# Gated state update, then self-attention, cross-attention and feed-forward layer

A Trainium2 kernel in raw Bass, and a series of changes to it. Each change is traced through the code, then its result is given.

The kernel runs a gated state update two batches at a time, then three phases over eight batches: self-attention `A1`, cross-attention `A2` and the feed-forward `FFN`. Operands are split into a rounded high part and a low remainder, and `product` adds three matmuls per term on TensorE. In `attention` the eight head pairs pass through a pipeline: TensorE makes scores, transposes and weighted values, ScalarE the exponentials and high parts, VectorE the maxima, reciprocals, low parts and normalisation, and GpSimd the bias, the inverse deviation and the split of the result. Buffers such as `p`, `pTh`, `negmax`, `expsum` and `rsw` hold two pairs, and layer normalisation for the next trip is threaded into the loop. Counting semaphores, one per step and phase, order the engines, while SP loads inputs and weights and stores results.

## The inputs

The reference program's inputs, by name, type and shape:

~~~text
x: float32 [8, 256, 256]
ctx_768: float32 [8, 120, 192]
L0_xattn_W_proj: float32 [192, 256]
L0_xattn_b_proj: float32 [256]
L0_xattn_g_state: float32 [256]
L0_xattn_beta_state: float32 [256]
L0_xattn_g_input: float32 [256]
L0_xattn_beta_input: float32 [256]
L0_xattn_g_out: float32 [256]
L0_xattn_beta_out: float32 [256]
L0_xattn_W_u: float32 [512, 256]
L0_xattn_b_u: float32 [256]
L0_xattn_W_r: float32 [512, 256]
L0_xattn_b_r: float32 [256]
L0_xattn_W_n: float32 [512, 256]
L0_xattn_b_n: float32 [256]
L1_xattn_ln1_g: float32 [256]
L1_xattn_ln1_b: float32 [256]
L1_xattn_a1_Wq: float32 [256, 1024]
L1_xattn_a1_Wk: float32 [256, 1024]
L1_xattn_a1_Wv: float32 [256, 1024]
L1_xattn_a1_Wo: float32 [1024, 256]
L1_xattn_a1_bo: float32 [256]
L1_xattn_ln2_g: float32 [256]
L1_xattn_ln2_b: float32 [256]
L1_xattn_a2_Wq: float32 [256, 1024]
L1_xattn_a2_Wk: float32 [192, 1024]
L1_xattn_a2_Wv: float32 [192, 1024]
L1_xattn_a2_Wo: float32 [1024, 256]
L1_xattn_a2_bo: float32 [256]
L1_xattn_ln3_g: float32 [256]
L1_xattn_ln3_b: float32 [256]
L1_xattn_ff_Wp: float32 [256, 2048]
L1_xattn_ff_bp: float32 [2048]
L1_xattn_ff_Wo: float32 [1024, 256]
L1_xattn_ff_bo: float32 [256]
~~~

## The kernel

This version passes the check below. Parts that the changes do not touch are left out, as marked.

~~~python
from collections import namedtuple
from contextlib import ExitStack
import concourse.bass as bass
from concourse import mybir
F32 = mybir.dt.float32
F32R = mybir.dt.float32r
ALU = mybir.AluOpType
ACT = mybir.ActivationFunctionType
AX = mybir.AxisListType
B, S, D = 8, 256, 256
SC, DC = 120, 192
HEADS, DH = 16, 64
PAIRS = HEADS // 2
FF = 1024
KT = D // 128
NT = S // 128
EPS = 1e-5
L0B = 2
L0T = L0B * NT
CH = 1024
STAGES = 4
VW = 3 * DH
PCOLS = ["L0_xattn_g_state", "L0_xattn_beta_state", "L0_xattn_g_input", "L0_xattn_beta_input",
# ... lines 24 to 26 left out
NPC = KT * len(PCOLS) + 2 * FF // 128
ROWS = ["L0_xattn_b_proj", "L0_xattn_g_out", "L0_xattn_beta_out", "L1_xattn_a1_bo", "L1_xattn_a2_bo", "L1_xattn_ff_bo"]
WSETS = [["L0_xattn_W_proj", "L0_xattn_W_r", "L0_xattn_W_u", "L0_xattn_W_n"],
# ... lines 30 to 32 left out
KTILES = {"L0_xattn_W_proj": 2, "L0_xattn_W_r": 4, "L0_xattn_W_u": 4, "L0_xattn_W_n": 4,
# ... lines 34 to 36 left out
NCOL = {w: D if w.startswith("L0") or w.endswith("Wo") else 2 * FF if w.endswith("Wp") else HEADS * DH for w in KTILES}
WIDTH = {w: KTILES[w] * NCOL[w] for w in KTILES}
WCHUNKS = [-(-sum(WIDTH[w] for w in ws) // CH) for ws in WSETS]
QCHUNKS = KT * HEADS * DH // CH
SPLITS = [(0, c) for c in range(4)] + [(1, c) for c in (4, 5, 6, 7, 0, 1, 2, 3)] + [(2, c) for c in range(8)] \
    + [(3, c) for c in range(6)]
EARLY = 8
AT_A1, AT_A2, AT_A2_WO, AT_FF = 12, 18, 20, 26
CHUNK_AT = [sum(WCHUNKS[:ph]) + c for ph, c in SPLITS]
Phase = namedtuple("Phase", "n sem cols gamma beta bias wo")
def build(nc, x, ctx_p, weights, params, rows, ident_in, x1_dram, x2_dram, x3_dram, out):
    es = ExitStack()
    with es:
        def sb(name, shape, dt=F32, where=es):
            return where.enter_context(nc.sbuf_tensor(name, shape, dt))
        def sem(name):
            return es.enter_context(nc.semaphore(name))
        WH = sb("w_hi", [128, 8 * CH], F32R)
        WL = sb("w_lo", [128, 8 * CH], F32R)
# ... lines 56 to 67 left out
        def pcol(name, kt):
            i = KT * PCOLS.index(name) + kt
            return pp[:, i:i + 1]
        def row(name):
            return rb[:, ROWS.index(name), :]
# ... lines 73 to 105 left out
        with ExitStack() as l1:
            xin = sb("x_in", [128, NT, D], where=l1)
            xhat = sb("xhat", [128, NT, D], where=l1)
            xb = sb("x_plus_bias", [128, NT, D], where=l1)
            hf = sb("hT", [128, KT, S], where=l1)
            hh = sb("hT_hi", [128, KT, S], F32R, where=l1)
            hl = sb("hT_lo", [128, KT, S], F32R, where=l1)
            xo = sb("x_out", [128, NT, D], where=l1)
            with ExitStack() as att:
                qkh = sb("qkT_hi", [128, PAIRS, 2, S], F32R, where=att)
                qkl = sb("qkT_lo", [128, PAIRS, 2, S], F32R, where=att)
                vh = sb("v_hi", [128, NT, PAIRS * VW], F32R, where=att)
                vl = sb("v_lo", [128, NT, PAIRS * VW], F32R, where=att)
                p = sb("p", [128, 2, 2, NT * S], where=att)
                pTh = sb("pT_hi", [128, 2, 2, NT * S], F32R, where=att)
                pTl = sb("pT_lo", [128, 2, 2, NT * S], F32R, where=att)
                negmax = sb("negmax", [128, 2, NT, 2], where=att)
                expsum = sb("expsum", [128, 2, NT, 2], where=att)
                rsw = sb("rsum_wide", [128, 2, NT, 2 * DH], where=att)
                rT = sb("rsumT", [128, S], where=att)
                of = sb("oT", [128, S], where=att)
                oh = sb("oT_hi", [128, PAIRS, S], F32R, where=att)
                ol = sb("oT_lo", [128, PAIRS, S], F32R, where=att)
                cin = sb("ctx_in", [SC, D], where=att)
                ch = sb("cT_hi", [128, KT, SC], F32R, where=att)
                cl = sb("cT_lo", [128, KT, SC], F32R, where=att)
            kdh = qkh[:, :, 1, 0:2 * SC]
            kdl = qkl[:, :, 1, 0:2 * SC]
            gl = p[:, 0, 0, :].rearrange("p (a n) -> p a n", a=2)
            fu = p[:, 0, 1, :].rearrange("p (a n) -> p a n", a=2)
            fh = qkh[:, :, 0, :]
            fl = qkl[:, :, 0, :]
        bank = [es.enter_context(nc.psum_tensor(f"bank{i}", [128, 512], F32)) for i in range(8)]
        consts_in = sem("consts_in")
        passed = sem("passed")
        neg_half_ready = sem("neg_half_ready")
        half_b_ready = sem("half_b_ready")
        zeros_ready = sem("zeros_ready")
        staged = [sem(f"weights_staged{i}") for i in range(STAGES)]
        w_hi_ready = sem("w_hi_ready")
        w_ready = sem("w_ready")
        z = {n: sem("l0_" + n) for n in (
            "in", "xT", "cT", "xT_full", "xT_hi", "xT_split", "cT_hi", "cT_split", "stats", "rstd", "xhat",
            "tokT", "tok", "tokT_hi", "tokT_split", "tok_full", "tok_hi", "tok_split", "scores", "negmax", "exp",
            "rsum", "pT", "pT_hi", "pT_split", "routed", "rt", "rstats", "rrstd", "rhat", "psT", "ps_full", "ps_hi",
            "ps_split", "inT", "in_full", "in_hi", "in_split", "gate_r", "tanh_r", "rps", "rps_hi", "rps_split",
            "gate_u", "tanh_u", "gate_n", "cand", "new", "new_step", "new_tok", "ostats", "orstd", "ohat", "out",
            "stored")}
        def phase_sems(tag, names):
            return {n: sem(f"{tag}_{n}") for n in names}
        LN = ("in", "xb", "stats", "rstd", "xhat", "hT", "h_full", "h_hi", "h_split", "out", "stored")
        AT = LN + ("qk", "qk_hi", "qk_lo", "v", "v_hi", "v_lo", "scores", "negmax", "exp", "rsum", "pT", "pT_hi",
                   "pT_lo", "rT", "rT_copied", "o", "o_norm", "o_hi", "o_lo", "wo", "c_in", "cT", "cT_hi", "cT_lo")
        a1 = phase_sems("a1", AT)
        a2 = phase_sems("a2", AT)
        f3 = phase_sems("ff", LN + ("up", "gelu", "glu", "f_hi", "f_lo", "down"))
        NI = B // L0B
        A1 = Phase(1, a1, S, "L1_xattn_ln1_g", "L1_xattn_ln1_b", "L1_xattn_a1_bo", "L1_xattn_a1_Wo")
        A2 = Phase(2, a2, SC, "L1_xattn_ln2_g", "L1_xattn_ln2_b", "L1_xattn_a2_bo", "L1_xattn_a2_Wo")
        FFN = Phase(3, f3, 0, "L1_xattn_ln3_g", "L1_xattn_ln3_b", "L1_xattn_ff_bo", "L1_xattn_ff_Wo")
        def wcols(phase, name, kt, lo_col, n):
            base = 0
            for w in WSETS[phase]:
                if w == name:
                    break
                base += WIDTH[w]
            a = base + kt * NCOL[name] + lo_col
            return WH[:, a:a + n], WL[:, a:a + n]
        def load_weights(sp, first, last):
            for n in range(first, last):
                if n >= STAGES:
                    sp.wait_ge(w_ready, n - STAGES + 1)
                sp.dma_start(stage[:, n % STAGES, :], weights[CHUNK_AT[n]]).then_inc(staged[n % STAGES], 16)
        def weights_hi(act, n):
            phase, c = SPLITS[n]
            act.wait_ge(staged[n % STAGES], 16 * (n // STAGES + 1))
            src, dst = stage[:, n % STAGES, :], WH[:, c * CH:(c + 1) * CH]
            if phase in (1, 2) and c < QCHUNKS:
                nc.scalar.mul(dst, src, DH ** -0.5).then_inc(w_hi_ready, 1)
            else:
                nc.scalar.copy(dst, src).then_inc(w_hi_ready, 1)
        def weights_lo(dve, n):
            phase, c = SPLITS[n]
            dve.wait_ge(staged[n % STAGES], 16 * (n // STAGES + 1))
            dve.wait_ge(w_hi_ready, n + 1)
            src, dst = stage[:, n % STAGES, :], WL[:, c * CH:(c + 1) * CH]
            hi = WH[:, c * CH:(c + 1) * CH].bitcast(F32)
            if phase in (1, 2) and c < QCHUNKS:
                nc.vector.scalar_tensor_tensor(out=dst, in0=src, scalar=DH ** -0.5, in1=hi,
                                               op0=ALU.mult, op1=ALU.subtract).then_inc(w_ready, 1)
            else:
                nc.vector.tensor_tensor(dst, src, hi, ALU.subtract).then_inc(w_ready, 1)
        def v_src(r, c):
            return bank[(4, 5, 2, 3)[c]][0:r, :].rearrange("p (g e d) -> p g e d", g=4, e=2)
        def v_dst(buf, r, c):
            half = slice(c % 2 * 4 * VW, (c % 2 + 1) * 4 * VW)
            return buf[0:r, c // 2, half].rearrange("p (g s d) -> p g s d", g=4, s=3)[:, :, 0:3:2, :]
        def c_src():
            return bank[7][:, :].rearrange("p (k n) -> p k n", k=KT)[:, :, 0:SC]
        def k_src(c, e):
            return bank[2 + c][e * DH:(e + 1) * DH, 0:4 * SC].rearrange("p (g n) -> p g n", g=4)
        def k_dst(buf, c, e):
            return buf[e * DH:(e + 1) * DH, 4 * c:4 * c + 4, e * SC:(e + 1) * SC]
        def q_src(c):
            return bank[(0, 1, 4, 5)[c]][:, :].rearrange("p (g n) -> p g n", g=2)
        def scores_at(cols, g, e, t):
            if cols == S:
                return bank[g % 2 * 2 + e][:, t * S:(t + 1) * S]
            return bank[g % 4][:, t * S + e * SC:t * S + (e + 1) * SC]
        def apart(engine):
            engine.sem_inc(passed, 1)
        block = es.enter_context(nc.Block())
        @block.sync
        def _(sp):
# ... lines 220 to 226 left out
            def batches(dram, first, n):
                return dram[bass.ds(first, n), :, :].rearrange("b (t p) d -> p (b t) d", p=128)
            def load_first(it):
                sp.dma_start(x0[:, :, :], batches(x, it * L0B, L0B)).then_inc(z["in"], 16)
                csrc = ctx_p[bass.ds(it * L0B, L0B), :, :].rearrange("b s d -> s b d")
                sp.dma_start(c0[:, :, :], csrc).then_inc(z["in"], 16)
            def store_first(it):
                sp.wait_ge(z["out"], it + 2)
                apart(sp)
                sp.dma_start(batches(x1_dram, it * L0B, L0B), xh0[:, :, :]).then_inc(z["stored"], 16)
            load_first(0)
            load_weights(sp, 0, AT_A1)
            with sp.Fori(0, NI - 1) as it:
                sp.wait_ge(z["xT"], it + 1)
                apart(sp)
                sp.wait_ge(z["cT"], it + 1)
                apart(sp)
                sp.wait_ge(z["xhat"], (it + 1) * L0T)
                apart(sp)
                load_first(it + 1)
# ... lines 247 to 251 left out
            def load(ph, it):
                sp.dma_start(xin[:, :, :], batches(source[ph.n], it, 1)).then_inc(ph.sem["in"], 16)
                if ph.n == 2:
                    sp.dma_start(cin[:, :], ctx_p[bass.ds(it, 1), :, :].rearrange("b s d -> (b s) d")
                                 ).then_inc(ph.sem["c_in"], 16)
            def store(ph, it):
                sp.wait_ge(ph.sem["out"], it + 1)
                apart(sp)
                sp.dma_start(batches(result[ph.n], it, 1), xo[:, :, :]).then_inc(ph.sem["stored"], 16)
            def iteration(ph, it, prev, nxt):
                if prev:
                    store(*prev)
                    if prev[0] is not ph:
                        sp.wait_ge(prev[0].sem["stored"], 16 * (B + 1))
                if nxt:
                    sp.wait_ge(ph.sem["xb"], it + 1)
                    apart(sp)
                    sp.wait_ge(ph.sem["xhat"], (it + 1) * NT)
                    apart(sp)
                    if ph is A2:
                        sp.wait_ge(a2["cT"], it + 1)
                        apart(sp)
                    if nxt[0] is not ph:
                        sp.wait_ge(ph.sem["stored"], 16 * B)
                    load(*nxt)
                if ph is FFN:
                    store(ph, it)
            load(A1, 0)
            load_weights(sp, AT_A1, AT_A1 + STAGES)
            iteration(A1, 0, None, (A1, 1))
            with sp.Fori(0, B - 2) as i:
                iteration(A1, i + 1, (A1, i), (A1, i + 2))
            iteration(A1, B - 1, (A1, B - 2), (A2, 0))
            load_weights(sp, AT_A1 + STAGES, AT_A2 + STAGES)
# ... lines 286 to 297 left out
        def _(pool):
            nc.gpsimd.memset(neg_half[:, :], -0.5).then_inc(neg_half_ready, 1)
            pool.wait_ge(neg_half_ready, 1)
            def inverse_std(dst, src, n, waited, count, done):
                pool.wait_ge(waited, count)
                nc.gpsimd.tensor_tensor(dst[:, 0:n], src[:, 0:n, 1], neg_half[:, 0:n], ALU.pow).then_inc(done, 1)
# ... lines 304 to 309 left out
            def add_bias(ph, it, prev):
                pool.wait_ge(ph.sem["in"], (it + 1) * 16)
                if prev:
                    pool.wait_ge(prev[0].sem["out"], prev[1] + 1)
                nc.gpsimd.tensor_tensor(xb[:, :, :], xin[:, :, :],
                                        row(ph.bias).unsqueeze(1).broadcast_to([128, NT, D]),
                                        ALU.add).then_inc(ph.sem["xb"], 1)
            def prepare(ph, it):
                inverse_std(rstd, mv, NT, ph.sem["stats"], (it + 1) * 3 * NT, ph.sem["rstd"])
            def attention(ph, it, prev, nxt):
                a = ph.sem
                add_bias(ph, it, prev)
                for g in range(PAIRS):
                    if g == 1:
                        prepare(*nxt)
                    pool.wait_ge(a["o_norm"], it * PAIRS + g + 1)
                    nc.gpsimd.tensor_tensor(oh[:, g, :], of[:, :], ones[:, :], ALU.mult).then_inc(a["o_hi"], 1)
                    pool.wait_ge(a["o_hi"], it * PAIRS + g + 1)
                    nc.gpsimd.tensor_tensor(ol[:, g, :], of[:, :], oh[:, g, :].bitcast(F32),
                                            ALU.subtract).then_inc(a["o_lo"], 1)
            def feed_forward(it, prev, nxt):
                add_bias(FFN, it, prev)
                if nxt:
                    prepare(*nxt)
            prepare(A1, 0)
            attention(A1, 0, None, (A1, 1))
# ... lines 336 to 347 left out
        def _(act):
# ... lines 349 to 354 left out
            with act.Fori(0, NI) as it:
# ... lines 356 to 360 left out
                last.then_inc(z["xT_hi"], 1)
                act.wait_ge(z["cT"], it + 1)
                cps = bank[2][:, :].rearrange("p (k n) -> p k n", k=KT)[:, :, 0:L0B * SC]
                nc.scalar.copy(cTh[:, :, :], cps).then_inc(z["cT_hi"], 1)
# ... lines 365 to 398 left out
            def prepare(ph, it, read=None):
                act.wait_ge(ph.sem["h_full"], (it + 1) * KT)
                if read:
                    act.wait_ge(*read)
                nc.scalar.copy(hh[:, :, :], hf[:, :, :]).then_inc(ph.sem["h_hi"], 1)
            def prepare_context(it):
                act.wait_ge(a2["cT"], it + 1)
                nc.scalar.copy(ch[:, :, :], c_src()).then_inc(a2["cT_hi"], 1)
            def softmax_pair(ph, it, g):
                a, cols = ph.sem, ph.cols
                for e in range(2):
                    per = 2 if cols == S else 1
                    act.wait_ge(a["negmax"], (it * PAIRS + g) * per + min(e + 1, per))
                    for t in range(NT):
                        last = nc.scalar.activation(p[:, g % 2, e, t * cols:(t + 1) * cols],
                                                    scores_at(cols, g, e, t), ACT.Exp,
                                                    bias=negmax[:, g % 2, t, e:e + 1],
                                                    accum_out=expsum[:, g % 2, t, e:e + 1])
                    last.then_inc(a["exp"], 1)
            def round_pT(ph, it, g):
                r, n = (128, NT * S) if ph.cols == S else (SC, S)
                for e in range(2):
                    act.wait_ge(ph.sem["pT"], it * HEADS + 2 * g + e + 1)
                    nc.scalar.copy(pTh[0:r, g % 2, e, 0:n], bank[4 + e][0:r, 0:n]).then_inc(ph.sem["pT_hi"], 1)
            def copy_rT(ph, it, g):
                act.wait_ge(ph.sem["o"], it * PAIRS + g + 1)
                nc.scalar.copy(rT[:, :], bank[6][:, S:2 * S]).then_inc(ph.sem["rT_copied"], 1)
            def project(ph, it, prev):
# ... lines 427 to 434 left out
                else:
                    for c in range(2):
# ... lines 437 to 440 left out
                        if c == 0:
                            copy_rT(*prev, PAIRS - 1)
                    for c in range(4):
                        act.wait_ge(a["qk"], it * 6 + 3 + c)
                        nc.scalar.copy(qkh[:, 2 * c:2 * c + 2, 0, :], q_src(c)).then_inc(a["qk_hi"], 1)
                softmax_pair(ph, it, 0)
                nv, r = (4, 128) if ph is A1 else (2, SC)
                for c in range(nv):
                    act.wait_ge(a["v"], it * nv + c + 1)
                    nc.scalar.copy(v_dst(vh, r, c), v_src(r, c)).then_inc(a["v_hi"], 1)
            def attention(ph, it, prev, nxt):
                project(ph, it, prev)
                if prev and prev[0] is A1 and ph is A2:
                    for n in (AT_A2, AT_A2 + 1):
                        act.wait_ge(a1["out"], B)
                        weights_hi(act, n)
                for s in range(1, PAIRS + 1):
                    if s < PAIRS:
                        softmax_pair(ph, it, s)
                    round_pT(ph, it, s - 1)
                    if s >= 2:
                        copy_rT(ph, it, s - 2)
                    if nxt[0] is not ph and s <= 6:
                        weights_hi(act, (AT_A1 if ph is A1 else AT_A2_WO) + s - 1)
                    if nxt[0] is A2 and s == 3:
                        prepare_context(nxt[1])
                    if s == 7:
                        prepare(*nxt)
            def feed_forward(it, prev, nxt):
                for j in range(FF // 128):
                    act.wait_ge(f3["up"], it * 8 + j + 1)
                    if j >= 2:
                        act.wait_ge(f3["glu"], it * 8 + j - 1)
                    nc.scalar.activation(gl[:, j % 2, :], bank[j % 4][:, S:2 * S], ACT.Gelu,
                                         bias=pp[:, NPC - 8 + j:NPC - 7 + j]).then_inc(f3["gelu"], 1)
                    if j >= 1:
                        round_f(it, j - 1)
                    if j == 1 and prev and prev[0] is A2:
                        copy_rT(*prev, PAIRS - 1)
                round_f(it, FF // 128 - 1)
                if nxt:
                    prepare(*nxt, read=(f3["up"], it * 8 + 8))
            def round_f(it, j):
                act.wait_ge(f3["glu"], it * 8 + j + 1)
                nc.scalar.copy(fh[:, j, :], fu[:, j % 2, :]).then_inc(f3["f_hi"], 1)
            act.wait_ge(z["out"], NI + 1)
            for n in range(EARLY, AT_A1):
# ... lines 488 to 502 left out
        def _(dve):
# ... lines 504 to 506 left out
            def statistics(src, dst, n, sm, base):
                for t in range(n):
                    nc.vector.bn_stats(st6[:, t, :], src(t)).then_inc(sm, 1)
                dve.wait_ge(sm, base + n)
                apart(dve)
                for t in range(n):
                    nc.vector.bn_aggr(dst[:, t, :], st6[:, t, :]).then_inc(sm, 1)
                dve.wait_ge(sm, base + 2 * n)
                for t in range(n):
                    nc.vector.tensor_scalar(dst[:, t, 1:2], dst[:, t, 1:2], EPS, None, ALU.add).then_inc(sm, 1)
            def normalise(dst, src, stat, inv, n, done):
                for t in range(n):
                    nc.vector.tensor_scalar(dst(t), src(t), stat[:, t, 0:1], inv[:, t:t + 1],
                                            ALU.subtract, ALU.mult).then_inc(done, 1)
            with dve.Fori(0, NI) as it:
# ... lines 522 to 548 left out
                last.then_inc(z["ps_full"], 1)
                dve.wait_ge(z["scores"], it + 1)
                nc.vector.tensor_reduce(nm0[:, :], bank[5][:, :].rearrange("p (t n) -> p t n", t=L0T)[:, :, 0:SC],
                                        AX.X, ALU.max, negate=True).then_inc(z["negmax"], 1)
# ... lines 553 to 557 left out
                dve.wait_ge(z["exp"], it + 1)
                nc.vector.reciprocal(rs0[:, :], sum0[:, :]).then_inc(z["rsum"], 1)
                dve.wait_ge(z["pT_hi"], it + 1)
                nc.vector.tensor_tensor(pTl0[:, :], bank[6][0:SC, :], pTh0[:, :].bitcast(F32),
                                        ALU.subtract).then_inc(z["pT_split"], 1)
                dve.wait_ge(z["ps_hi"], it + 1)
                nc.vector.tensor_tensor(psl[:, :, :], psf[:, :, :], psh[:, :, :].bitcast(F32),
                                        ALU.subtract).then_inc(z["ps_split"], 1)
                dve.wait_ge(z["rsum"], it + 1)
                dve.wait_ge(z["routed"], it + 1)
                for t in range(L0T):
# ... lines 569 to 617 left out
            def prepare_stats(ph, it):
                dve.wait_ge(ph.sem["in"], 16 * (it + 1))
                statistics(lambda t: xin[:, t, :], mv, NT, ph.sem["stats"], it * 3 * NT)
            def prepare_xhat(ph, it):
                dve.wait_ge(ph.sem["rstd"], it + 1)
                normalise(lambda t: xhat[:, t, :], lambda t: xin[:, t, :], mv, rstd, NT, ph.sem["xhat"])
            def prepare_full(ph, it, bk):
                dve.wait_ge(ph.sem["hT"], it + 1)
                for kt in range(KT):
                    nc.vector.tensor_scalar(hf[:, kt, :], bank[bk][:, kt * S:(kt + 1) * S], pcol(ph.gamma, kt),
                                            pcol(ph.beta, kt), ALU.mult, ALU.add).then_inc(ph.sem["h_full"], 1)
            def prepare_lo(ph, it):
                dve.wait_ge(ph.sem["h_hi"], it + 1)
                nc.vector.tensor_tensor(hl[:, :, :], hf[:, :, :], hh[:, :, :].bitcast(F32),
                                        ALU.subtract).then_inc(ph.sem["h_split"], 1)
            def prepare_context(it):
                dve.wait_ge(a2["cT_hi"], it + 1)
                nc.vector.tensor_tensor(cl[:, :, :], c_src(), ch[:, :, :].bitcast(F32),
                                        ALU.subtract).then_inc(a2["cT_lo"], 1)
            def row_max(ph, it, g):
                a = ph.sem
                dve.wait_ge(a["scores"], it * PAIRS + g + 1)
                if ph.cols == S:
                    for e in range(2):
                        nc.vector.tensor_reduce(negmax[:, g % 2, :, e],
                                                bank[g % 2 * 2 + e][:, :].rearrange("p (t n) -> p t n", t=NT),
                                                AX.X, ALU.max, negate=True).then_inc(a["negmax"], 1)
                else:
                    nc.vector.tensor_reduce(
                        negmax[:, g % 2, :, :],
                        bank[g % 4][:, :].rearrange("p (t n) -> p t n", t=NT)[:, :, 0:2 * SC]
                        .rearrange("p t (e n) -> p t e n", e=2), AX.X, ALU.max, negate=True
                    ).then_inc(a["negmax"], 1)
            def inverse_sums(ph, it, g):
                dve.wait_ge(ph.sem["exp"], it * HEADS + 2 * g + 2)
                nc.vector.reciprocal(rsw[:, g % 2, :, :].rearrange("p t (e d) -> p (t e) d", e=2),
                                     expsum[:, g % 2, :, :].rearrange("p t e -> p (t e)").unsqueeze(2)
                                     .broadcast_to([128, NT * 2, DH])).then_inc(ph.sem["rsum"], 1)
            def pT_low(ph, it, g):
                r, n = (128, NT * S) if ph.cols == S else (SC, S)
                for e in range(2):
                    dve.wait_ge(ph.sem["pT_hi"], it * HEADS + 2 * g + e + 1)
                    nc.vector.tensor_tensor(pTl[0:r, g % 2, e, 0:n], bank[4 + e][0:r, 0:n],
                                            pTh[0:r, g % 2, e, 0:n].bitcast(F32),
                                            ALU.subtract).then_inc(ph.sem["pT_lo"], 1)
            def normalise_o(ph, it, g):
                dve.wait_ge(ph.sem["rT_copied"], it * PAIRS + g + 1)
                if g >= 1:
                    dve.wait_ge(ph.sem["o_lo"], it * PAIRS + g)
                nc.vector.tensor_tensor(of[:, :], bank[6][:, 0:S], rT[:, :], ALU.mult).then_inc(ph.sem["o_norm"], 1)
            def residual(ph, it, first):
                a = ph.sem
                dve.wait_ge(a["xb"], it + 1)
                dve.wait_ge(a["stored"], 16 * (it + 1))
                if first and ph is not A1:
                    dve.wait_ge((a1 if ph is A2 else a2)["stored"], 16 * (B + 1))
                if ph is FFN:
                    dve.wait_ge(a["down"], it + 1)
                else:
# ... lines 677 to 680 left out
            def project(ph, it, prev):
# ... lines 682 to 689 left out
                else:
                    for c in range(2):
# ... lines 692 to 696 left out
                        if c == 0:
                            normalise_o(*prev[0:2], PAIRS - 1)
                    for c in range(4):
                        dve.wait_ge(a["qk_hi"], it * 6 + 3 + c)
                        nc.vector.tensor_tensor(qkl[:, 2 * c:2 * c + 2, 0, :], q_src(c),
                                                qkh[:, 2 * c:2 * c + 2, 0, :].bitcast(F32),
                                                ALU.subtract).then_inc(a["qk_lo"], 1)
                row_max(ph, it, 0)
                if prev:
                    residual(*prev)
                nv, r = (4, 128) if ph is A1 else (2, SC)
                for c in range(nv):
                    dve.wait_ge(a["v_hi"], it * nv + c + 1)
                    nc.vector.tensor_tensor(v_dst(vl, r, c), v_src(r, c), v_dst(vh, r, c).bitcast(F32),
                                            ALU.subtract).then_inc(a["v_lo"], 1)
            def attention(ph, it, prev, nxt):
                project(ph, it, prev)
                if prev and prev[0] is A1 and ph is A2:
                    for n in (AT_A2, AT_A2 + 1):
                        weights_lo(dve, n)
                for s in range(1, PAIRS + 1):
                    if s < PAIRS:
                        row_max(ph, it, s)
                    inverse_sums(ph, it, s - 1)
                    pT_low(ph, it, s - 1)
                    if s >= 2:
                        normalise_o(ph, it, s - 2)
                    if nxt[0] is not ph and s <= 6:
                        weights_lo(dve, (AT_A1 if ph is A1 else AT_A2_WO) + s - 1)
                    if s == 2:
                        prepare_stats(*nxt)
                    if s == 3:
                        prepare_xhat(*nxt)
                    if s == 4 and nxt[0] is A2:
                        prepare_context(nxt[1])
                    if s == 6:
                        prepare_full(*nxt, 7)
                    if s == 7:
                        prepare_lo(*nxt)
            def f_low(it, j):
                dve.wait_ge(f3["f_hi"], it * 8 + j + 1)
                nc.vector.tensor_tensor(fl[:, j, :], fu[:, j % 2, :], fh[:, j, :].bitcast(F32),
                                        ALU.subtract).then_inc(f3["f_lo"], 1)
            def feed_forward(it, prev, nxt):
                for j in range(FF // 128):
                    dve.wait_ge(f3["gelu"], it * 8 + j + 1)
                    if j >= 2:
                        dve.wait_ge(f3["f_lo"], it * 8 + j - 1)
                    nc.vector.scalar_tensor_tensor(out=fu[:, j % 2, :], in0=bank[j % 4][:, 0:S],
                                                   scalar=pp[:, NPC - 16 + j:NPC - 15 + j], in1=gl[:, j % 2, :],
                                                   op0=ALU.add, op1=ALU.mult).then_inc(f3["glu"], 1)
                    if j >= 1:
                        f_low(it, j - 1)
                    if prev:
                        if j == 1:
                            normalise_o(*prev[0:2], PAIRS - 1)
                        if j == 3:
                            residual(*prev)
                    if nxt:
                        if j == 3:
                            prepare_stats(*nxt)
                        if j == 4:
                            prepare_xhat(*nxt)
                        if j == 7:
                            prepare_full(*nxt, 4)
                f_low(it, FF // 128 - 1)
                if nxt:
                    prepare_lo(*nxt)
                residual(FFN, it, isinstance(it, int) and it == 0)
# ... lines 766 to 793 left out
        def _(pe):
            def product(dst, terms):
                n = len(terms)
                for i, ((lh, ll), (rh, rl)) in enumerate(terms):
                    nc.tensor.matmul(dst, lh, rh, start=(i == 0), stop=False)
                    nc.tensor.matmul(dst, lh, rl, start=False, stop=False)
                    last = nc.tensor.matmul(dst, ll, rh, start=False, stop=(i == n - 1))
                return last
            pe.wait_ge(consts_in, 16 * (2 + len(ROWS)))
            pe.wait_ge(w_ready, WCHUNKS[0])
            with pe.Fori(0, NI) as it:
# ... lines 805 to 811 left out
                for c in range(L0B):
                    for kt in range(KT):
                        last = nc.tensor.transpose(bank[2][:, kt * 256 + c * SC:kt * 256 + (c + 1) * SC],
                                                   c0[:, c, kt * 128:(kt + 1) * 128], ident[0:SC, 0:SC])
                last.then_inc(z["cT"], 1)
                pe.wait_ge(z["xhat"], L0T * (it + 1))
                for t in range(L0T):
                    for kt in range(KT):
# ... lines 820 to 836 left out
                for t in range(L0T):
                    tt, cc = slice(t * 128, (t + 1) * 128), slice(t // NT * SC, (t // NT + 1) * SC)
                    last = product(bank[5][:, t * 128:t * 128 + SC],
                                   [((xTh[:, kt, tt], xTl[:, kt, tt]), (tTh[:, kt, cc], tTl[:, kt, cc]))
                                    for kt in range(KT)])
                last.then_inc(z["scores"], 1)
                pe.wait_ge(z["exp"], it + 1)
                pe.wait_ge(z["ps_full"], it + 1)
# ... lines 845 to 862 left out
                def gate(dst, name, m, state_h, state_l):
                    terms = [(wcols(0, name, 2 + kt, m * 128, 128), (inh[:, kt, :], inl[:, kt, :])) for kt in range(KT)]
                    terms += [(wcols(0, name, kt, m * 128, 128), (state_h[:, kt, :], state_l[:, kt, :]))
                              for kt in range(KT)]
                    return product(dst, terms)
# ... lines 868 to 880 left out
            def prepare(ph, it, bk):
                pe.wait_ge(ph.sem["xhat"], NT * (it + 1))
                for t in range(NT):
                    for kt in range(KT):
                        last = nc.tensor.transpose(bank[bk][:, kt * S + t * 128:kt * S + (t + 1) * 128],
                                                   xhat[:, t, kt * 128:(kt + 1) * 128], ident[:, :])
                last.then_inc(ph.sem["hT"], 1)
            def prepare_context(it):
                pe.wait_ge(a2["c_in"], 16 * (it + 1))
                for kt in range(KT):
                    last = nc.tensor.transpose(bank[7][:, kt * 256:kt * 256 + SC], cin[:, kt * 128:(kt + 1) * 128],
                                               ident[0:SC, 0:SC])
                last.then_inc(a2["cT"], 1)
            def scores(ph, it, g):
                if g >= 2:
                    pe.wait_ge(ph.sem["exp"], it * HEADS + 2 * (g - 1))
                for t in range(NT):
                    tt = slice(t * 128, (t + 1) * 128)
                    if ph.cols == S:
                        for n, (lhs, rhs) in enumerate(((qkh, qkh), (qkh, qkl), (qkl, qkh))):
                            for e in range(2):
                                pr = slice(e * DH, (e + 1) * DH)
                                last = nc.tensor.matmul(bank[g % 2 * 2 + e][:, t * S:(t + 1) * S],
                                                        lhs[pr, g, 0, tt], rhs[pr, g, 1, :],
                                                        start=(n == 0), stop=(n == 2))
                    else:
                        last = product(bank[g % 4][:, t * S:t * S + 2 * SC],
                                       [((qkh[:, g, 0, tt], qkl[:, g, 0, tt]), (kdh[:, g, :], kdl[:, g, :]))])
                last.then_inc(ph.sem["scores"], 1)
            def transpose_p(ph, it, g):
                cols = ph.cols
                for e in range(2):
                    pe.wait_ge(ph.sem["exp"], it * HEADS + 2 * g + e + 1)
                    if g >= 1:
                        pe.wait_ge(ph.sem["pT_lo"], it * HEADS + 2 * g + e - 1)
                    for t in range(NT):
                        for j in range(NT if cols == S else 1):
                            n = min(cols, 128)
                            last = nc.tensor.transpose(bank[4 + e][0:n, j * S + t * 128:j * S + (t + 1) * 128],
                                                       p[:, g % 2, e, t * cols + j * 128:t * cols + j * 128 + n],
                                                       ident[:, :])
                    last.then_inc(ph.sem["pT"], 1)
            def weighted_values(ph, it, g):
                cols, a = ph.cols, ph.sem
                r = min(cols, 128)
                pe.wait_ge(a["rsum"], it * PAIRS + g + 1)
                if g >= 1:
                    pe.wait_ge(a["o_norm"], it * PAIRS + g)
                for t in range(NT):
                    nc.tensor.transpose(bank[6][:, S + t * 128:S + (t + 1) * 128], rsw[:, g % 2, t, :], ident[:, :])
                terms = []
                for e in range(2):
                    for j in range(NT if cols == S else 1):
                        vc = slice(g * VW + e * DH, g * VW + e * DH + 128)
                        pc = slice(j * S, (j + 1) * S)
                        terms.append(((vh[0:r, j, vc], vl[0:r, j, vc]), (pTh[0:r, g % 2, e, pc], pTl[0:r, g % 2, e, pc])))
                pe.wait_ge(a["pT_lo"], it * HEADS + 2 * g + 2)
                product(bank[6][:, 0:S], terms).then_inc(a["o"], 1)
# ... lines 939 to 975 left out
            def project_cross(it, prev):
                pe.wait_ge(a2["cT_lo"], it + 1)
                cT = [(ch[:, kt, :], cl[:, kt, :]) for kt in range(KT)]
                for c in range(2):
                    for g in range(4):
                        last = product(bank[2 + c][:, g * SC:(g + 1) * SC],
                                       [(wcols(2, "L1_xattn_a2_Wk", kt, (4 * c + g) * 128, 128), cT[kt])
                                        for kt in range(KT)])
                    last.then_inc(a2["qk"], 1)
                    if c == 0:
                        weighted_values(*prev, PAIRS - 1)
                pe.wait_ge(a2["h_split"], it + 1)
                for c in range(4):
                    for g in range(2):
                        last = product(bank[(0, 1, 4, 5)[c]][:, g * S:(g + 1) * S],
                                       [(wcols(2, "L1_xattn_a2_Wq", kt, (2 * c + g) * 128, 128),
                                         (hh[:, kt, :], hl[:, kt, :])) for kt in range(KT)])
                    last.then_inc(a2["qk"], 1)
                pe.wait_ge(a2["qk_lo"], it * 6 + 3)
                scores(A2, it, 0)
                project_out(*prev)
                pe.wait_ge(a2["qk_lo"], (it + 1) * 6)
                for c in range(2):
                    product(bank[4 + c][0:SC, :], [(cT[kt], wcols(2, "L1_xattn_a2_Wv", kt, c * 512, 512))
                                                   for kt in range(KT)]).then_inc(a2["v"], 1)
                pe.wait_ge(a2["v_lo"], (it + 1) * 2)
            def attention(ph, it, prev, nxt):
                if ph is A1:
                    project_self(it, prev)
                else:
                    project_cross(it, prev)
                scores(ph, it, 1)
                if prev:
                    pe.wait_ge(prev[0].sem["out"], prev[1] + 1)
                for s in range(PAIRS):
                    if 1 <= s < PAIRS - 1:
                        scores(ph, it, s + 1)
                    transpose_p(ph, it, s)
                    if s >= 1:
                        weighted_values(ph, it, s - 1)
                    if s == 2 and nxt[0] is A2:
                        prepare_context(nxt[1])
                    if s == 5:
                        if nxt[0] is A2:
                            pe.wait_ge(a2["cT_lo"], nxt[1] + 1)
                        prepare(*nxt, 7)
            def feed_forward(it, prev, nxt):
                pe.wait_ge(f3["h_split"], it + 1)
                for j in range(FF // 128):
                    if j >= 4:
                        pe.wait_ge(f3["glu"], it * 8 + j - 3)
                    for i in range(2):
                        last = product(bank[j % 4][:, i * S:(i + 1) * S],
                                       [(wcols(3, "L1_xattn_ff_Wp", kt, i * FF + j * 128, 128),
                                         (hh[:, kt, :], hl[:, kt, :])) for kt in range(KT)])
                    last.then_inc(f3["up"], 1)
                    if j == 1 and prev[0] is A2:
                        weighted_values(*prev, PAIRS - 1)
                    if j == 3:
                        if prev[0] is A2:
                            project_out(*prev)
                        pe.wait_ge(prev[0].sem["out"], prev[1] + 1)
                    if j >= 4:
                        down(it, j - 4)
                    if j == 6 and nxt:
                        prepare(*nxt, 4)
                for j in range(4, FF // 128):
                    down(it, j)
# ... lines 1044 to 1074 left out
def kernel(**inputs):
# ... lines 1076 to 1081 left out
    def tiles(w):
        k, n = w.shape
        kt = -(-k // 128)
        padded = _np.zeros((kt * 128, n), f32)
        padded[:k] = w
        return padded.reshape(kt, 128, n).transpose(1, 0, 2).reshape(128, kt * n)
# ... lines 1088 to 1107 left out
    aps = [nc.dram_tensor(n, v.shape, _mybir.dt.float32, kind="ExternalInput").ap() for n, v in arrays.items()]
    mid = [nc.dram_tensor(f"x{i}_dram", (B, S, D), _mybir.dt.float32, kind="Internal").ap() for i in (1, 2, 3)]
    out = nc.dram_tensor("out_0_dram", (B, S, D), _mybir.dt.float32, kind="ExternalOutput").ap()
# ... lines 1111 to 1113 left out
~~~

## The check

Each version is built for the chip and then run in the instruction-level simulator with its race detector on. The run must end, and the outputs must be finite and agree with the reference within bounds. A version can fail by a data race (a PSUM bank conflict among them), a semaphore race, a deadlock, NaN or inf, wrong values, a read of memory that it has not written, or a refusal by the build. The simulator fills memory that was never written with NaN and refuses most reads of bytes that still belong to an earlier tile.

## Change 1, to the kernel above

~~~diff
--- before.py
+++ after.py
@@ -131,10 +131,10 @@
                 cl = sb("cT_lo", [128, KT, SC], F32R, where=att)
             kdh = qkh[:, :, 1, 0:2 * SC]
             kdl = qkl[:, :, 1, 0:2 * SC]
-            gl = p[:, 0, 0, :].rearrange("p (a n) -> p a n", a=2)
-            fu = p[:, 0, 1, :].rearrange("p (a n) -> p a n", a=2)
             fh = qkh[:, :, 0, :]
             fl = qkl[:, :, 0, :]
+            gl = sb("gelu", [128, 2, S], where=l1)
+            fu = sb("ff_f", [128, 2, S], where=l1)
         bank = [es.enter_context(nc.psum_tensor(f"bank{i}", [128, 512], F32)) for i in range(8)]
         consts_in = sem("consts_in")
         passed = sem("passed")
~~~

The Gelu and gated-product buffers `gl` and `fu` stop being views of `p` and become the separate tensors `gelu` and `ff_f`, entered on `l1` after the `att` block. Two things are to be checked: whether `gelu` and `ff_f` share no bytes with `fh` and `fl` while `feed_forward` uses them, and whether the last A2 attention has finished with whatever bytes they occupy before `feed_forward` writes them.

`att` closes before the new lines, so `gelu` is allocated where `att` began, at the first byte of `qkh`. A pair of `qkh` takes 2·256·4 = 2048 bytes a partition; `gelu` covers pair 0 and `ff_f` pair 1. Hence `gl[:, 0, :]` is `fh[:, 0, :]`, and `fu[:, 0, :]` is `fh[:, 1, :]`. ScalarE issues Gelu 0, Gelu 1, `round_f(it, 0)`, Gelu 2. `round_f` fills `fh[:, 0, :]`, which `f_low(it, 0)` reads on VectorE behind gated product 1. Gelu 2 rewrites those bytes after `act.wait_ge(f3["glu"], it * 8 + j - 1)`, count 1 in trip 0, which proves only gated product 0. Nothing holds Gelu 2 until that read ends: a race.

A second fault is `round_f(it, 1)`, which writes `fu[:, 0, :]` while `f_low(it, 0)` may be reading it. Gelu 2 precedes it on ScalarE.

In A2 pairs 0 and 1 of `qkh` feed `scores`, after VectorE's reads are covered by `qk_lo`. The first Gelu awaits `up` from later matmuls, and the Trainium skill's TensorE page has matmuls complete in program order. That place holds.

Verdict: it fails with a data race.

Result: the version failed with a data race.

~~~text
RaceCondition: Single-core race (core 0)
WRITE(gelu) without proper synchronization with prior op READ(qkT_hi) which is DVE instruction #1477, but this WRITE is only synchronized with DVE instructions through #1475.
Prior Instruction I-3164 : DVE TensorTensor wait:S[ff_f_hi]>=1 out=[dt.float32r@qkT_lo_set:[[4096, 128], [1, 256]]] in=[dt.float32@ff_f_set:[[512, 128], [1, 256]], dt.float32@qkT_hi_set:[[4096, 128], [1, 256]]] op=AluOpType.subtract  update:S[ff_f_lo]++1
Current Instruction I-1725 : ACT Activation wait:S[ff_glu]>=1 out=[dt.float32@gelu_set:[[512, 128], [1, 256]]] in=[dt.float32@bank2_set+256:[[512, 128], [1, 256]], dt.float32@params_pp_set+38:[[44, 128], [1, 1]], 1, 0] func=ActivationFunctionType.Gelu  update:S[ff_gelu]++1
~~~

## Change 2, to the kernel above

~~~diff
--- before.py
+++ after.py
@@ -121,6 +121,7 @@
                 pTl = sb("pT_lo", [128, 2, 2, NT * S], F32R, where=att)
                 negmax = sb("negmax", [128, 2, NT, 2], where=att)
                 expsum = sb("expsum", [128, 2, NT, 2], where=att)
+                rs = sb("rsum", [128, 2, NT * 2], where=att)
                 rsw = sb("rsum_wide", [128, 2, NT, 2 * DH], where=att)
                 rT = sb("rsumT", [128, S], where=att)
                 of = sb("oT", [128, S], where=att)
@@ -650,9 +651,12 @@
                     ).then_inc(a["negmax"], 1)
             def inverse_sums(ph, it, g):
                 dve.wait_ge(ph.sem["exp"], it * HEADS + 2 * g + 2)
-                nc.vector.reciprocal(rsw[:, g % 2, :, :].rearrange("p t (e d) -> p (t e) d", e=2),
-                                     expsum[:, g % 2, :, :].rearrange("p t e -> p (t e)").unsqueeze(2)
-                                     .broadcast_to([128, NT * 2, DH])).then_inc(ph.sem["rsum"], 1)
+                nc.vector.reciprocal(rs[:, g % 2, :], expsum[:, g % 2, :, :].rearrange("p t e -> p (t e)")
+                                     ).then_inc(ph.sem["rsum"], 1)
+                dve.wait_ge(ph.sem["rsum"], 2 * (it * PAIRS + g) + 1)
+                nc.vector.tensor_copy(rsw[:, g % 2, :, :].rearrange("p t (e d) -> p (t e) d", e=2),
+                                      rs[:, g % 2, :].unsqueeze(2).broadcast_to([128, NT * 2, DH])
+                                      ).then_inc(ph.sem["rsum"], 1)
             def pT_low(ph, it, g):
                 r, n = (128, NT * S) if ph.cols == S else (SC, S)
                 for e in range(2):
~~~

`inverse_sums` now takes the reciprocal into a small buffer `rs` and then broadcasts it into `rsw` with a `tensor_copy`, each instruction incrementing `rsum`. Two things are to be checked: whether the waits passed before the `rsw` transposes in `weighted_values` ensure that pair's `tensor_copy` has finished, and whether the wait on `rsum` between the two instructions is met only after that pair's reciprocal.

Each pair now adds 2 to `rsum`, while `weighted_values` still awaits `it * PAIRS + g + 1`, so for `g` = 7 in trip 0 the count 8 is reached at pair 3's copy. The other waits carry the order. For `g` ≥ 1 TensorE awaits `o_norm` at `it * PAIRS + g`, the increment of `normalise_o` for pair g-1. VectorE issues that in step s = g+1, behind `inverse_sums` and both `pT_low` subtractions of pair g. For `g` = 0, `transpose_p` of pair 1 comes first and its second half awaits `pT_lo` at `it * HEADS + 2`, pair 0's second subtraction, behind pair 0's copy with one subtraction between. The Trainium skill gives VectorE a strict FIFO queue and has measured one intervening instruction to remove a stale read on that engine. The copy has finished for every pair.

Before the reciprocal of pair n = `it * PAIRS + g`, exactly 2n increments have been issued, and only `inverse_sums` increments this semaphore. The wait asks for 2n + 1, so it needs every earlier increment and this reciprocal's own. It also proves the copy of pair n-1 done before pair n+1 rewrites that pair's slot of `rs`.

Verdict: it passes the check.

Result: the version passed the check.

## Change 3, on top of change 2

~~~diff
--- before.py
+++ after.py
@@ -321,7 +321,7 @@
                 a = ph.sem
                 add_bias(ph, it, prev)
                 for g in range(PAIRS):
-                    if g == 1:
+                    if g == 2:
                         prepare(*nxt)
                     pool.wait_ge(a["o_norm"], it * PAIRS + g + 1)
                     nc.gpsimd.tensor_tensor(oh[:, g, :], of[:, :], ones[:, :], ALU.mult).then_inc(a["o_hi"], 1)
@@ -927,7 +927,7 @@
             def weighted_values(ph, it, g):
                 cols, a = ph.cols, ph.sem
                 r = min(cols, 128)
-                pe.wait_ge(a["rsum"], it * PAIRS + g + 1)
+                pe.wait_ge(a["rsum"], 2 * (it * PAIRS + g + 1))
                 if g >= 1:
                     pe.wait_ge(a["o_norm"], it * PAIRS + g)
                 for t in range(NT):
@@ -1012,14 +1012,14 @@
                 if prev:
                     pe.wait_ge(prev[0].sem["out"], prev[1] + 1)
                 for s in range(PAIRS):
-                    if 1 <= s < PAIRS - 1:
-                        scores(ph, it, s + 1)
                     transpose_p(ph, it, s)
+                    if s + 2 < PAIRS:
+                        scores(ph, it, s + 2)
                     if s >= 1:
                         weighted_values(ph, it, s - 1)
-                    if s == 2 and nxt[0] is A2:
+                    if s == 1 and nxt[0] is A2:
                         prepare_context(nxt[1])
-                    if s == 5:
+                    if s == 4:
                         if nxt[0] is A2:
                             pe.wait_ge(a2["cT_lo"], nxt[1] + 1)
                         prepare(*nxt, 7)
~~~

TensorE now issues `transpose_p` before the scores two pairs ahead and its preparation steps one step earlier, GpSimd calls `prepare` one pair later, and `weighted_values` waits for two `rsum` increments per pair. Two things are to be checked: whether the waits of TensorE, ScalarE, VectorE and GpSimd form no cycle under the new order, and whether `scores` overwrites a bank only after its readers have finished.

At loop step s TensorE issues `transpose_p` of pair s, `scores` of pair s+2, then `weighted_values` of pair s-1. These need the exponentials of pair s, and of pair s-1 both `rsum` increments and `pT_lo`, and `o_norm` of pair s-2: all from step s of ScalarE and VectorE, or at s = 0 from `project`. Those steps in turn need scores s, transposes s-1 and weighted values s-2, which TensorE issued by step s-1. The extra steps fit: `prepare_context` at 1 feeds ScalarE at 3 and VectorE at 4, and `prepare` at 4 needs `xhat` from VectorE's step 3 and, for a next A2 trip, `cT_lo` from its step 4. GpSimd gives that `rstd` after pair 1, whose `normalise_o` stands before `prepare_xhat` in the same step. `hT` is awaited at step 6. Every wait points backwards, so no cycle exists.

`scores` for pair g awaits `exp` at `it * HEADS + 2 * (g - 1)`, both halves of pair g-2, the very count that `transpose_p` has just awaited. In A1 the banks `g % 2 * 2 + e` last held pair g-2; its exponentials read them and themselves awaited `negmax`, so `row_max` had finished too. In A2 `bank[g % 4]` last held pair g-4, or for g of 2 and 3 the work of `project_cross`, covered by `qk_lo` and by the wait on `out` before the loop. Both readers are done.

Verdict: it passes the check.

Result: the version passed the check.

## Change 4, on top of change 2

~~~diff
--- before.py
+++ after.py
@@ -321,7 +321,7 @@
                 a = ph.sem
                 add_bias(ph, it, prev)
                 for g in range(PAIRS):
-                    if g == 1:
+                    if g == 2:
                         prepare(*nxt)
                     pool.wait_ge(a["o_norm"], it * PAIRS + g + 1)
                     nc.gpsimd.tensor_tensor(oh[:, g, :], of[:, :], ones[:, :], ALU.mult).then_inc(a["o_hi"], 1)
@@ -455,17 +455,17 @@
                     for n in (AT_A2, AT_A2 + 1):
                         act.wait_ge(a1["out"], B)
                         weights_hi(act, n)
-                for s in range(1, PAIRS + 1):
-                    if s < PAIRS:
-                        softmax_pair(ph, it, s)
-                    round_pT(ph, it, s - 1)
-                    if s >= 2:
-                        copy_rT(ph, it, s - 2)
-                    if nxt[0] is not ph and s <= 6:
+                for s in range(PAIRS):
+                    round_pT(ph, it, s)
+                    if s + 1 < PAIRS:
+                        softmax_pair(ph, it, s + 1)
+                    if s >= 1:
+                        copy_rT(ph, it, s - 1)
+                    if nxt[0] is not ph and 1 <= s <= 6:
                         weights_hi(act, (AT_A1 if ph is A1 else AT_A2_WO) + s - 1)
-                    if nxt[0] is A2 and s == 3:
+                    if nxt[0] is A2 and s == 2:
                         prepare_context(nxt[1])
-                    if s == 7:
+                    if s == 6:
                         prepare(*nxt)
             def feed_forward(it, prev, nxt):
                 for j in range(FF // 128):
@@ -718,24 +718,25 @@
                 if prev and prev[0] is A1 and ph is A2:
                     for n in (AT_A2, AT_A2 + 1):
                         weights_lo(dve, n)
-                for s in range(1, PAIRS + 1):
-                    if s < PAIRS:
-                        row_max(ph, it, s)
-                    inverse_sums(ph, it, s - 1)
-                    pT_low(ph, it, s - 1)
-                    if s >= 2:
-                        normalise_o(ph, it, s - 2)
-                    if nxt[0] is not ph and s <= 6:
+                row_max(ph, it, 1)
+                for s in range(PAIRS):
+                    inverse_sums(ph, it, s)
+                    pT_low(ph, it, s)
+                    if s + 2 < PAIRS:
+                        row_max(ph, it, s + 2)
+                    if s >= 1:
+                        normalise_o(ph, it, s - 1)
+                    if nxt[0] is not ph and 1 <= s <= 6:
                         weights_lo(dve, (AT_A1 if ph is A1 else AT_A2_WO) + s - 1)
                     if s == 2:
                         prepare_stats(*nxt)
                     if s == 3:
                         prepare_xhat(*nxt)
-                    if s == 4 and nxt[0] is A2:
-                        prepare_context(nxt[1])
+                        if nxt[0] is A2:
+                            prepare_context(nxt[1])
+                    if s == 5:
+                        prepare_full(*nxt, 7)
                     if s == 6:
-                        prepare_full(*nxt, 7)
-                    if s == 7:
                         prepare_lo(*nxt)
             def f_low(it, j):
                 dve.wait_ge(f3["f_hi"], it * 8 + j + 1)
@@ -927,7 +928,7 @@
             def weighted_values(ph, it, g):
                 cols, a = ph.cols, ph.sem
                 r = min(cols, 128)
-                pe.wait_ge(a["rsum"], it * PAIRS + g + 1)
+                pe.wait_ge(a["rsum"], 2 * (it * PAIRS + g + 1))
                 if g >= 1:
                     pe.wait_ge(a["o_norm"], it * PAIRS + g)
                 for t in range(NT):
~~~

The ScalarE and VectorE attention loops are reordered with next-phase steps moved, GpSimd calls `prepare` one pair later, and `weighted_values` waits for two `rsum` increments per pair. Two things are to be checked: whether `row_max` two pairs ahead and the moved preparation steps form no wait cycle with TensorE's unchanged order, and whether `negmax`, `expsum`, `p` and `pT_hi` slots are rewritten only after their readers finish.

TensorE's step s still issues `scores` s+1, `transpose_p` s and `weighted_values` s-1. It needs exponentials s, `rsum` and `pT_lo` of pair s-1 and `o_norm` of pair s-2, all now from steps up to s-1 of ScalarE and VectorE. At step s, VectorE's `row_max` s+2 needs the scores that open TensorE's step s+1; these await exponentials s, from ScalarE's step s-1. The moved steps follow suit: `cT` leaves TensorE at 2, ScalarE copies it at 2, and VectorE's `prepare_xhat` and `prepare_context` at 3 precede TensorE's `prepare` at 5. `prepare_full` at 5 needs that `hT`, ScalarE's `prepare` at 6 needs `h_full`, and `prepare_lo` follows. No circle closes.

For pair g of 2 or more, `row_max` awaits scores that awaited the exponentials of g-2, so `negmax` is free. `softmax_pair` awaits that `row_max`, issued behind `inverse_sums` of g-2, whose inner `rsum` wait proved its read of `expsum`. It also follows `round_pT` of g-2, which awaited both transposes out of `p`. `round_pT` follows `copy_rT` of g-2, which awaited `o`; that product had awaited `pT_lo`, so both readers of `pT_hi` were done.

Verdict: it passes the check.

Result: the version passed the check.

## Change 5, to the kernel above

~~~diff
--- before.py
+++ after.py
@@ -727,11 +727,11 @@
                         prepare_stats(*nxt)
                     if s == 3:
                         prepare_xhat(*nxt)
-                    if s == 4 and nxt[0] is A2:
-                        prepare_context(nxt[1])
+                        if nxt[0] is A2:
+                            prepare_context(nxt[1])
+                    if s == 5:
+                        prepare_full(*nxt, 7)
                     if s == 6:
-                        prepare_full(*nxt, 7)
-                    if s == 7:
                         prepare_lo(*nxt)
             def f_low(it, j):
                 dve.wait_ge(f3["f_hi"], it * 8 + j + 1)
~~~

In VectorE's `attention` loop, `prepare_context`, `prepare_full` and `prepare_lo` each move one step earlier, while the other engines keep their order. Two things are to be checked: whether ScalarE can reach the `h_hi` increment that `prepare_lo` awaits without needing a later VectorE step, and whether TensorE can reach the `hT` increment that `prepare_full` awaits without needing a later VectorE step.

VectorE's `prepare_lo` now stands at step s == 6 and awaits `h_hi` at `it + 1`. ScalarE gives that count of `h_hi` in its own `prepare(*nxt)`, still under `if s == 7:`, where `softmax_pair(ph, it, s)` for pair 7 comes first. In the first A1 attention that call awaits `negmax` at 7·2 + 1 = 15. Pairs 0 to 6 have supplied 14, and the fifteenth comes from `row_max` of pair 7, at the top of VectorE's step 7, behind the `prepare_lo` at step 6. So VectorE waits for ScalarE's `h_hi`, ScalarE for VectorE's `negmax`, and the circle is closed.

`prepare_full` at step 5 awaits `hT`. TensorE's `prepare` follows scores 6, transposes 5 and weighted values 4. These need `row_max` 5, `inverse_sums` 4, `pT_low` 4 and `normalise_o` 3, all ahead of `prepare_full` in VectorE's step 5 or earlier, plus `xhat` from step 3. That place holds, so VectorE gets through to step 6 and stops there.

TensorE then stops at `transpose_p` of pair 7 for want of `exp`, and GpSimd at pair 5 for want of its `o_norm`. The kernel never ends.

Verdict: it deadlocks.

Result: the version deadlocked.

~~~text
DeadlockException: Deadlock detected!
simulate(): machine quiescent with 29 timeline(s) still parked — deadlock:
  core 0 I-153: parked on SemWait { wait: SyncWait { sync_type: semaphore, id: 175, ant_name: Some("a1_out"), wait_mode: sem_ge_reg, wait_value: None, wait_reg: Some("SP_tmp_150") }, receive_overhead_ns: 0 }
  core 0 I-2225: parked on SemWait { wait: SyncWait { sync_type: semaphore, id: 173, ant_name: Some("a1_h_hi"), wait_mode: sem_ge_imm, wait_value: Some(2), wait_reg: None }, receive_overhead_ns: 7 }
  core 0 I-2227: parked on DeviceAcquire { device: Engine { engine: DVE, component: WAIT_STAGE }, role: OTHER, parts: DeviceParts { mask: 65535, mode: 0 } }
  core 0 I-2228: parked on DeviceAcquire { device: Engine { engine: DVE, component: WAIT_STAGE }, role: OTHER, parts: DeviceParts { mask: 65535, mode: 0 } }
[cut]
~~~

## Change 6, to the kernel above

~~~diff
--- before.py
+++ after.py
@@ -923,7 +923,7 @@
             def weighted_values(ph, it, g):
                 cols, a = ph.cols, ph.sem
                 r = min(cols, 128)
-                pe.wait_ge(a["rsum"], it * PAIRS + g + 1)
+                pe.wait_ge(a["rsum"], 2 * (it * PAIRS + g + 1))
                 if g >= 1:
                     pe.wait_ge(a["o_norm"], it * PAIRS + g)
                 for t in range(NT):
~~~

The wait on `rsum` in `weighted_values` now asks for twice the previous count. Two things are to be checked: whether the increments that `inverse_sums` gives `rsum` can reach the awaited count without any further progress of TensorE, and whether the wait, once met, ensures that the `rsw` slot holds the reciprocals of pair `g` when it is transposed.

`inverse_sums` adds one to `rsum` per pair. In trip 0 the wait asks for 2 at `g` = 0, which pair 1's reciprocal supplies: it needs exponentials 1, and `row_max` 2 ahead of it needs scores 2, issued before `weighted_values` of pair 0. That call proceeds. At `g` = 1 the wait asks for 4, the reciprocal of pair 3, in VectorE's step 4. In step 3 VectorE issues `row_max` 3, the reciprocal of pair 2 (`rsum` = 3), `pT_low` 2 and then `normalise_o` of pair 1, which awaits `rT_copied` at 2. ScalarE's `copy_rT` of pair 1 awaits `o` at 2, which only TensorE's `weighted_values` of pair 1 gives. TensorE is inside that call with `rsum` at 3 of 4. The circle TensorE, VectorE, ScalarE is closed.

`rsw` has two slots. For `g` = 0 the count 2 means pairs 0 and 1 are in their slots, and pair 2 cannot follow before `normalise_o` of pair 0, so the slot is right. For `g` = 1 the count 4 would mean that pair 3 had rewritten slot 1. That second fault is never reached, since the wait itself is never met.

Verdict: it deadlocks.

Result: the version deadlocked.

~~~text
DeadlockException: Deadlock detected!
simulate(): machine quiescent with 30 timeline(s) still parked — deadlock:
  core 0 I-153: parked on SemWait { wait: SyncWait { sync_type: semaphore, id: 175, ant_name: Some("a1_out"), wait_mode: sem_ge_reg, wait_value: None, wait_reg: Some("SP_tmp_150") }, receive_overhead_ns: 0 }
  core 0 I-2180: parked on SemWait { wait: SyncWait { sync_type: semaphore, id: 191, ant_name: Some("a1_rT_copied"), wait_mode: sem_ge_imm, wait_value: Some(2), wait_reg: None }, receive_overhead_ns: 11 }
  core 0 I-344: parked on SemWait { wait: SyncWait { sync_type: semaphore, id: 193, ant_name: Some("a1_o_norm"), wait_mode: sem_ge_imm, wait_value: Some(2), wait_reg: None }, receive_overhead_ns: 35 }
[cut]
~~~

## Change 7, to the kernel above

~~~diff
--- before.py
+++ after.py
@@ -266,11 +266,6 @@
                 if nxt:
                     sp.wait_ge(ph.sem["xb"], it + 1)
                     apart(sp)
-                    sp.wait_ge(ph.sem["xhat"], (it + 1) * NT)
-                    apart(sp)
-                    if ph is A2:
-                        sp.wait_ge(a2["cT"], it + 1)
-                        apart(sp)
                     if nxt[0] is not ph:
                         sp.wait_ge(ph.sem["stored"], 16 * B)
                     load(*nxt)
~~~

SP no longer waits for `xhat`, nor in A2 for `cT`, before it loads the next input, and keeps the wait on `xb`. Two things are to be checked: whether `xb` implies in every iteration, including one without `prev`, that `normalise` has finished reading `xin`, and whether it implies in A2 that the transposes in `prepare_context` have finished reading `cin`.

`xb` comes from GpSimd's `add_bias`, which awaits `in` and, `if prev:`, the `out` of the trip before. In the first A1 trip `prev` is `None`. GpSimd's order there is `prepare(A1, 0)`, which awaits `stats` and increments `rstd`, then the addition into `xb`. VectorE's `prepare_xhat` awaits that `rstd`, and `normalise` then reads `xin` in two `tensor_scalar` instructions. So the addition and the normalisation both follow the same GpSimd instruction, on different engines and with no order between them. `xb` at 1 proves that the statistics have finished, and nothing about `normalise`. SP passes `sp.wait_ge(ph.sem["xb"], it + 1)` and issues `load(A1, 1)`, whose DMA writes `xin` while VectorE may still be reading trip 0 from it. This is a race, and it exists on a chip as well.

In A2 the transposes out of `cin` for trip `it` belong to the preceding attention. VectorE's `prepare_context` there awaits `cT_hi`, which ScalarE gives after `cT`, and only afterwards does VectorE call `residual(*prev)` in `project`. `add_bias` has a `prev` there and awaits its `out`. That place does not decide; the first A1 trip does.

Verdict: it fails with a data race.

Result: the version failed with a data race.

~~~text
RaceCondition: Single-core race (core 0)
WRITE(x_in) without proper synchronization with prior op READ(x_in) which is DVE instruction #359, but this WRITE is only synchronized with DVE instructions through #358. The current op is SDMA packets on HWDGE queue of SP (qSPDynamicHW) engines 0,1,2,3,4,5,6,7,8,9,10,11,12,13,14,15 (#37 on engine 0).
Prior Instruction I-2078 : DVE TensorScalarPtr wait:S[a1_rstd]>=1 out=[dt.float32@xhat_set:[[512, 128], [1, 256]]] in=[dt.float32@x_in_set:[[512, 128], [1, 256]], dt.float32@mean_var_set:[[8, 128], [1, 1]], dt.float32@rstd_set:[[4, 128], [1, 1]]] op0=AluOpType.subtract reverse0=False op1=AluOpType.mult reverse1=False apply_transpose=False is_tensor_scalar_addr=False is_scalar_tensor_tensor=False is_tensor_tensor_scan=False negate_second_output=False  update:S[a1_xhat]++1
[cut]
~~~

## Change 8, on top of change 2

~~~diff
--- before.py
+++ after.py
@@ -121,7 +121,7 @@
                 pTl = sb("pT_lo", [128, 2, 2, NT * S], F32R, where=att)
                 negmax = sb("negmax", [128, 2, NT, 2], where=att)
                 expsum = sb("expsum", [128, 2, NT, 2], where=att)
-                rs = sb("rsum", [128, 2, NT * 2], where=att)
+                rs = sb("rsum", [128, NT * 2], where=att)
                 rsw = sb("rsum_wide", [128, 2, NT, 2 * DH], where=att)
                 rT = sb("rsumT", [128, S], where=att)
                 of = sb("oT", [128, S], where=att)
@@ -651,11 +651,11 @@
                     ).then_inc(a["negmax"], 1)
             def inverse_sums(ph, it, g):
                 dve.wait_ge(ph.sem["exp"], it * HEADS + 2 * g + 2)
-                nc.vector.reciprocal(rs[:, g % 2, :], expsum[:, g % 2, :, :].rearrange("p t e -> p (t e)")
+                nc.vector.reciprocal(rs[:, :], expsum[:, g % 2, :, :].rearrange("p t e -> p (t e)")
                                      ).then_inc(ph.sem["rsum"], 1)
                 dve.wait_ge(ph.sem["rsum"], 2 * (it * PAIRS + g) + 1)
                 nc.vector.tensor_copy(rsw[:, g % 2, :, :].rearrange("p t (e d) -> p (t e) d", e=2),
-                                      rs[:, g % 2, :].unsqueeze(2).broadcast_to([128, NT * 2, DH])
+                                      rs[:, :].unsqueeze(2).broadcast_to([128, NT * 2, DH])
                                       ).then_inc(ph.sem["rsum"], 1)
             def pT_low(ph, it, g):
                 r, n = (128, NT * S) if ph.cols == S else (SC, S)
@@ -927,7 +927,7 @@
             def weighted_values(ph, it, g):
                 cols, a = ph.cols, ph.sem
                 r = min(cols, 128)
-                pe.wait_ge(a["rsum"], it * PAIRS + g + 1)
+                pe.wait_ge(a["rsum"], 2 * (it * PAIRS + g + 1))
                 if g >= 1:
                     pe.wait_ge(a["o_norm"], it * PAIRS + g)
                 for t in range(NT):
~~~

The buffer `rs` loses its two slots, so all pairs share one, and `weighted_values` waits for two `rsum` increments per pair. Two things are to be checked: whether the `tensor_copy` of one pair has finished reading `rs` before the next pair's reciprocal overwrites it, and whether the `rsum` counts awaited in `inverse_sums` and `weighted_values` match the increments issued by then.

All pairs now share `rs[:, :]`. For pair 0 VectorE issues the reciprocal, the wait on `rsum`, and the `tensor_copy` that reads `rs`. Then come two `pT_low` subtractions, `row_max` of pair 2 and pair 1's reciprocal, which overwrites `rs`. Its wait is `exp` at 4 in trip 0: ScalarE's exponentials of pair 1, released by `row_max` 1, which is older than the copy. `row_max` 2 awaits scores 2, and these await only the exponentials of pair 0. `pT_hi` comes from transposes of `p`. None of these waits follows from the increment of the copy or of a later VectorE instruction, so the write is unordered against the read and the race detector objects. On a chip the data should survive: the Trainium skill gives VectorE a strict FIFO queue, and four instructions separate copy and reciprocal in A1.

The counts themselves agree. Before pair n's copy, 2n + 1 increments have been issued and 2n + 1 are awaited; `weighted_values` awaits 2n + 2, exactly through that copy. The wait for 2n + 1 would indeed prove the copy of pair n-1, whose increment is number 2n, but it stands after the reciprocal that has already rewritten `rs`.

Verdict: it fails with a data race.

Result: the version failed with a data race.

~~~text
RaceCondition: Single-core race (core 0)
WRITE(rsum) without proper synchronization with prior op READ(rsum) which is DVE instruction #381, but this WRITE is only synchronized with DVE instructions through #380.
Prior Instruction I-2146 : DVE TensorCopy wait:S[a1_rsum]>=1 out=[dt.float32@rsum_wide_set:[[512, 128], [1, 256]]] in=[dt.float32@rsum_set:[[4, 128], [1, 4], [0, 64]]]  update:S[a1_rsum]++1
Current Instruction I-2155 : DVE Reciprocal wait:S[a1_exp]>=4 out=[dt.float32@rsum_set:[[4, 128], [1, 4]]] in=[dt.float32@expsum_set+4:[[8, 128], [1, 4]]]  update:S[a1_rsum]++1
~~~

## Change 9, to the kernel above

~~~diff
--- before.py
+++ after.py
@@ -1008,14 +1008,14 @@
                 if prev:
                     pe.wait_ge(prev[0].sem["out"], prev[1] + 1)
                 for s in range(PAIRS):
-                    if 1 <= s < PAIRS - 1:
-                        scores(ph, it, s + 1)
                     transpose_p(ph, it, s)
+                    if s + 2 < PAIRS:
+                        scores(ph, it, s + 2)
                     if s >= 1:
                         weighted_values(ph, it, s - 1)
-                    if s == 2 and nxt[0] is A2:
+                    if s == 1 and nxt[0] is A2:
                         prepare_context(nxt[1])
-                    if s == 5:
+                    if s == 4:
                         if nxt[0] is A2:
                             pe.wait_ge(a2["cT_lo"], nxt[1] + 1)
                         prepare(*nxt, 7)
~~~

TensorE's `attention` loop now issues `transpose_p` before the scores two pairs ahead, and runs `prepare_context` and `prepare` one step earlier. Two things are to be checked: whether the waits on `xhat` and `cT_lo` before the earlier `prepare` can be met without later TensorE work, and whether the score banks and `bank[7]` are overwritten only after ScalarE and VectorE have finished reading them.

TensorE's `prepare` at s == 4 follows `weighted_values` of pair 3, which awaits `o_norm` at `it * PAIRS + 3`. VectorE gives that in its step 4, behind `prepare_xhat` of step 3; the `rstd` needed there comes from GpSimd after pair 0 and the statistics of step 2. `cT_lo` comes from VectorE's `prepare_context` behind that `normalise_o` in the same step. It needs `cT_hi`, copied by ScalarE at step 3 from transposes that TensorE issued at s == 1. Nothing in this chain lies beyond TensorE's present point, so both waits are met.

`scores` of pair s+2 awaits `exp` at `it * HEADS + 2 * (s + 1)`, the count that `transpose_p` of pair s has just awaited. It covers the exponentials of pair s, which themselves awaited `negmax`, so ScalarE and VectorE have both left the A1 banks; A2's bank for pair s+2 held a still older pair, or for pairs 2 and 3 the work of `project_cross`, covered by `qk_lo` and by the wait on `out` before the loop.

In the earlier attention `prepare_full` read `bank[7]` at VectorE's step 6. `transpose_p` of pair 7 there awaited pair 6's `pT_lo`, from step 7 of the same FIFO queue. The wait on `out` before the loop covers `residual` as well. Within this loop, `cT_lo` follows both readers of `c_src()` before `prepare` writes.

Verdict: it passes the check.

Result: the version passed the check.
